# A change to a kernel

A Trainium2 kernel in Tile for eight cores. Each change is traced through the code before it is run; then its result is given, and at the end why.

## The inputs

From the reference program:

~~~python
kernel_name = 'mk_seq_preln_d1_jaxref_r8_9bf31f'
~~~

The reference program's inputs, by name, type and shape, before any split over the cores:

~~~text
L0_attn_hidden_states: bfloat16 [8, 512, 128]
L0_attn_Wq: bfloat16 [128, 512]
L0_attn_Wk: bfloat16 [128, 512]
L0_attn_Wv: bfloat16 [128, 512]
L0_attn_Wbeta: bfloat16 [128, 64]
L0_attn_Wtg: bfloat16 [128, 64]
L0_attn_mode_logits: bfloat16 [8, 8]
L0_attn_log_decay: bfloat16 [8, 8]
L0_attn_omega_log_scale: bfloat16 [8, 8]
L0_attn_Wg: bfloat16 [128, 512]
L0_attn_Wo: bfloat16 [512, 128]
L0_ffn_gate_w: bfloat16 [8, 128]
L0_ffn_w13_weight: bfloat16 [8, 512, 128]
L0_ffn_w2_weight: bfloat16 [8, 128, 256]
~~~

## The kernel

This version passes the check below.

~~~python
import math
from concourse import mybir
import concourse.bass as bass
from concourse.kernels.custom_comms.mesh import tile_mesh_allgather_device, tile_mesh_alltoall_device
F32 = mybir.dt.float32
BF = mybir.dt.bfloat16
I32 = mybir.dt.int32
ALU = mybir.AluOpType
AF = mybir.ActivationFunctionType
AX = mybir.AxisListType
R8 = ("core_a", "core_b", "hbm")
GROUPS = [list(range(8))]
def input_shard_spec():
    return {
        "L0_attn_Wq": (None, R8),
        "L0_attn_Wk": (None, R8),
        "L0_attn_Wv": (None, R8),
        "L0_attn_Wg": (None, R8),
        "L0_attn_Wbeta": (None, R8),
        "L0_attn_Wtg": (None, R8),
        "L0_attn_mode_logits": (R8, None),
        "L0_attn_log_decay": (R8, None),
        "L0_attn_omega_log_scale": (R8, None),
    }
def kernel(tc, ins, outs):
    nc = tc.nc
    class Engine:
        def __init__(self, eng):
            self.eng, self.pin = eng, False
        def __getattr__(self, name):
            call = getattr(self.eng, name)
            def made(*args, **kw):
                ins = call(*args, **kw)
                if self.pin:
                    tc.keep_in_program_order(ins)
                return ins
            return made
    V, A, P, T = Engine(nc.vector), Engine(nc.scalar), Engine(nc.gpsimd), Engine(nc.tensor)
    PE = T
    x_in = ins["L0_attn_hidden_states"]
    out = outs[0]
    from contextlib import ExitStack
    with tc.psum_pool(name="ps", bufs=2) as psp, ExitStack() as stack, ExitStack() as phase:
        BATCH = ((0, 2), (2, 1), (3, 1))
        CST = ("XB0", "XB1", "vsel", "zer", "eps5", "idf", "idb", "mine0", "mine1", "mine2")
        WRK = ("kg", "qg", "Kd", "gC", "PT", "XT", "S0", "S1", "Sg0", "Sg1", "r", "u", "Vn", "gT", "NA", "X", "xtmp", "M")
        pools = {n: stack.enter_context(tc.sbuf_pool(name=n, bufs=b)) for n, b in (("cst", 1), ("wrk", 2))}
        for n, b in (("rcst", 1), ("rwrk", 2)):
            pools[n] = phase.enter_context(tc.sbuf_pool(name=n, bufs=b))
        _nm = [0]
        def ct(shape, dt, name):
            return pools["cst" if name in CST else "rcst"].tile(shape, dt, name=name)
        def wt(shape, dt, tag, bufs=2):
            _nm[0] += 1
            return pools["wrk" if tag in WRK else "rwrk"].tile(shape, dt, name="%s_%d" % (tag, _nm[0]), tag=tag, bufs=bufs)
        PSB = {"a": 2, "b": 1, "c": 2, "d": 2, "e": 1}
        def pt(tag, dt=F32, cols=512):
            _nm[0] += 1
            return psp.tile([128, cols], dt, name="ps%s_%d" % (tag, _nm[0]), tag="ps" + tag, bufs=PSB[tag])
        def mm(o, l, r, start=True, stop=True):
            return PE.matmul(o, l, r, start=start, stop=stop, skip_group_check=True)
        xt = {}
        def load_x(c4):
            t = wt([128, 8, 128], BF, "xt", 1)
            nc.sync.dma_start(out=t[:], in_=x_in[:, c4 * 128:(c4 + 1) * 128, :].rearrange("b t d -> t b d"))
            xt[c4] = t
        Wq = ct([128, 2, 64], BF, "Wq")
        Wk = ct([128, 2, 64], BF, "Wk")
        Wv = ct([128, 64], BF, "Wv")
        Wg = ct([128, 64], BF, "Wg")
        Wgt = ct([128, 16], BF, "Wgt")
        par = ct([128, 24], BF, "par")
        for j, n in enumerate(("mode_logits", "log_decay", "omega_log_scale")):
            nc.scalar.dma_start(out=par[:, j * 8:j * 8 + 8], in_=ins["L0_attn_" + n][0:1, :].to_broadcast([128, 8]))
        load_x(0)
        for w, n in ((Wq, "Wq"), (Wk, "Wk")):
            nc.sync.dma_start(out=w[:, 0, :], in_=ins["L0_attn_" + n][:, :])
            nc.sync.dma_start(out=w[:, 1, :], in_=ins["L0_attn_" + n][:, :])
        nc.sync.dma_start(out=Wv[:], in_=ins["L0_attn_Wv"][:, :])
        nc.sync.dma_start(out=Wg[:], in_=ins["L0_attn_Wg"][:, :])
        nc.scalar.dma_start(out=Wgt[:, 0:8], in_=ins["L0_attn_Wtg"][:, :])
        nc.scalar.dma_start(out=Wgt[:, 8:16], in_=ins["L0_attn_Wbeta"][:, :])
        load_x(1)
        eps6 = ct([128, 1], F32, "eps6")
        P.memset(eps6[:], 1e-6)
        eps5 = ct([128, 1], F32, "eps5")
        P.memset(eps5[:], 1e-5)
        pidx = ct([128, 1], I32, "pidx")
        for q in range(4):
            P.iota(pidx[32 * q:32 * q + 32], pattern=[[0, 1]], base=0, channel_multiplier=1)
        tpi = wt([128, 512], I32, "kg", 8)
        P.iota(tpi[:], pattern=[[1, 512]], base=0, channel_multiplier=0)
        idf = ct([128, 128], F32, "idf")
        P.memset(idf[:], 1.0)
        P.affine_select(out=idf[:], in_=idf[:], pattern=[[-1, 128]], compare_op=ALU.is_equal, fill=0.0, base=0, channel_multiplier=1)
        idb = ct([128, 128], BF, "idb")
        P.tensor_copy(idb[:], idf[:])
        tri = ct([128, 128], F32, "tri")
        P.memset(tri[:], 1.0)
        P.affine_select(out=tri[:], in_=tri[:], pattern=[[1, 128]], compare_op=ALU.is_ge, fill=0.0, base=0, channel_multiplier=-1)
        t4 = tri[:].rearrange("p (a b) -> p a b", a=4)
        P.affine_select(out=t4, in_=t4, pattern=[[-32, 4], [0, 32]], compare_op=ALU.is_ge, fill=0.0, base=0, channel_multiplier=1)
        P.affine_select(out=t4, in_=t4, pattern=[[32, 4], [0, 32]], compare_op=ALU.is_ge, fill=0.0, base=31, channel_multiplier=-1)
        ntri = ct([128, 128], F32, "ntri")
        P.tensor_scalar(ntri[:], tri[:], -1.0, None, op0=ALU.mult)
        perm = ct([128, 2, 2, 32], BF, "perm")
        id4 = idb[:].rearrange("p (a h b) -> p a h b", a=2, h=2)
        P.tensor_copy(perm[:, :, 0, :], id4[:, :, 1, :])
        P.tensor_scalar(perm[:, :, 1, :], id4[:, :, 0, :], -1.0, None, op0=ALU.mult)
        half = ct([128, 128], BF, "half")
        P.memset(half[:], 0.5)
        zer = ct([128, 128], BF, "zer")
        P.memset(zer[:], 0.0)
        selE = []
        for mp2 in range(2):
            s = ct([128, 128], BF, "selE%d" % mp2)[64:72]
            P.memset(s, 1.0)
            s2 = s.rearrange("p (a b) -> p a b", a=2)
            P.affine_select(out=s2, in_=s2, pattern=[[-2, 2], [0, 64]], compare_op=ALU.is_ge, fill=0.0, base=-4 * mp2, channel_multiplier=1)
            P.affine_select(out=s2, in_=s2, pattern=[[2, 2], [0, 64]], compare_op=ALU.is_ge, fill=0.0, base=1 + 4 * mp2, channel_multiplier=-1)
            selE.append(s)
        base = ct([128, 32], BF, "base")
        P.memset(base[:], 0.0)
        bm = base[96:128]
        P.affine_select(out=bm, in_=bm, pattern=[[1, 32]], compare_op=ALU.is_ge, fill=-30000.0, base=0, channel_multiplier=-1)
        RH = [ct([128, 16, 4, 32], BF, "RH%d" % i) for i in range(2)]
        for t in RH:
            for h in range(2):
                d = t[32 * h:32 * h + 32].rearrange("p q c t -> p q (c t)")
                V.tensor_copy(d, idb[32 * h:32 * h + 32, 32 * h:32 * h + 16].unsqueeze(2).to_broadcast([32, 16, 128]))
            V.tensor_copy(t[96:128].rearrange("p q c t -> p (q c) t"), base[96:128, :].unsqueeze(1).to_broadcast([32, 64, 32]))
        LA = ct([128, 16, 128], BF, "LA")
        P.memset(LA[0:64], 0.0)
        sg = ct([128, 128], BF, "sg")
        P.memset(sg[:], 0.0)
        g8 = sg[64:72]
        P.memset(g8, 1.0)
        s4 = g8.rearrange("p (a b) -> p a b", a=4)
        P.affine_select(out=s4, in_=s4, pattern=[[-2, 4], [0, 32]], compare_op=ALU.is_ge, fill=0.0, base=0, channel_multiplier=1)
        P.affine_select(out=s4, in_=s4, pattern=[[2, 4], [0, 32]], compare_op=ALU.is_ge, fill=0.0, base=1, channel_multiplier=-1)
        P.tensor_copy(sg[96:128].rearrange("p (a b) -> p a b", a=4), idb[96:128, 96:128].unsqueeze(1).to_broadcast([32, 4, 32]))
        V.tensor_copy(LA[64:128], sg[64:128].unsqueeze(1).to_broadcast([64, 16, 128]))
        for t in RH:
            V.memset(t[64:96], 0.0)
        RG = {}
        NB = 2
        kqI = []
        for i in range(NB):
            t = ct([128, 33, 64], BF, "kqI%d" % i)
            kqI.append(t)
        def fill_ident():
            for t in kqI:
                for h in range(2):
                    V.tensor_copy(t[64 * h:64 * h + 64, 32, :], idb[64 * h:64 * h + 64, 64 * h:64 * h + 64])
        A.preload_act_table_set("natural_log_exp_and_others")
        def ln_rows(src, dst, nt, order=None):
            st = wt([128, nt, 6], F32, "bst")
            mv = wt([128, nt, 2], F32, "bmv")
            for i in range(nt):
                V.bn_stats(st[:, i, :], src[:, i, :])
            for i in range(nt):
                V.bn_aggr(mv[:, i, :], st[:, i, :])
            with order or ExitStack():
                A.activation(mv[:, :, 1], mv[:, :, 1], AF.Ln, bias=eps5[:])
                A.activation(mv[:, :, 1], mv[:, :, 1], AF.Exp, scale=-0.5)
            for i in range(nt):
                V.tensor_scalar(dst[:, i, :], src[:, i, :], mv[:, i, 0:1], mv[:, i, 1:2], op0=ALU.subtract, op1=ALU.mult)
        def norm_x(c4, late=False):
            xn = wt([128, 8, 128], BF, "xn", 1)
            ln_rows(xt[c4], xn, 8, tc.issue_after(relog.ins) if late and c4 < 2 else None)
            return xn
        normed = {0: norm_x(0)}
        parf = ct([128, 24], F32, "parf")
        V.tensor_copy(parf[:], par[:])
        mx = ct([128, 1], F32, "mx")
        V.tensor_reduce(mx[:], parf[:, 0:8], axis=AX.X, op=ALU.max)
        we = ct([128, 8], F32, "we")
        V.tensor_scalar(we[:], parf[:, 0:8], mx[:], None, op0=ALU.subtract)
        A.activation(we[:], we[:], AF.Exp)
        wsum = ct([128, 1], F32, "wsum")
        V.tensor_reduce(wsum[:], we[:], axis=AX.X, op=ALU.add)
        V.reciprocal(wsum[:], wsum[:])
        V.tensor_scalar(we[:], we[:], wsum[:], 0.125, op0=ALU.mult, op1=ALU.mult)
        vsel = ct([128, 2, 4, 4, 32], BF, "vsel")
        for m in range(8):
            V.tensor_scalar(vsel[:, m // 4, :, m % 4, :], idb[:].rearrange("p (c t) -> p c t", c=4), we[:, m:m + 1], -1.0, op0=ALU.mult, op1=ALU.mult)
        lrho = ct([128, 8], F32, "lrho")
        lt = ct([128, 8], F32, "lt")
        A.activation(lt[:], parf[:, 8:16], AF.Abs)
        A.activation(lt[:], lt[:], AF.Exp, scale=-1.0)
        A.activation(lt[:], lt[:], AF.Ln, bias=1.0)
        V.tensor_scalar(lrho[:], parf[:, 8:16], -1.0, 0.0, op0=ALU.mult, op1=ALU.min)
        V.tensor_tensor(out=lrho[:], in0=lrho[:], in1=lt[:], op=ALU.subtract)
        pf = ct([128, 1], F32, "pf")
        V.tensor_copy(pf[:], pidx[:])
        V.tensor_scalar(pf[:], pf[:], -math.log(10000.0) / 32.0, None, op0=ALU.mult)
        freq = ct([128, 2, 2], F32, "freq")
        for h in range(2):
            sl = slice(64 * h, 64 * h + 64)
            V.tensor_copy(freq[sl], parf[sl, 16:24].rearrange("p (mq mp m2) -> p m2 mp mq", mq=2, mp=2)[:, h])
        A.activation(freq[:], freq[:], AF.Exp, bias=pf[:])
        V.tensor_scalar(freq[:], freq[:], 1.0 / (2.0 * math.pi), None, op0=ALU.mult)
        fr = freq[:].rearrange("p a b -> p (a b)")
        tpf = wt([128, 512], F32, "qg", 9)
        V.tensor_copy(tpf[:], tpi[:])
        cosk = ct([128, 4, 512], BF, "cosk")
        sink = ct([128, 4, 512], BF, "sink")
        MAGIC = 12582912.0
        M4 = [128, 4, 128]
        hs_ = []
        for c4 in range(4):
            ts = slice(c4 * 128, c4 * 128 + 128)
            u = wt(M4, F32, "kg", 8)
            E = V if c4 < 2 else P
            E.tensor_tensor(out=u[:], in0=tpf[:, ts].unsqueeze(1).to_broadcast(M4), in1=fr.unsqueeze(2).to_broadcast(M4), op=ALU.mult)
            n = wt(M4, F32, "qg", 9)
            E.tensor_scalar(n[:], u[:], MAGIC, MAGIC, op0=ALU.add, op1=ALU.subtract)
            E.tensor_tensor(out=u[:], in0=u[:], in1=n[:], op=ALU.subtract)
            h_ = wt(M4, F32, "Kd", 8)
            i1 = A.activation(h_[:], u[:], AF.Sin, scale=math.pi)
            if c4 == 0:
                tc.keep_in_program_order(i1)
            A.activation(sink[:, :, ts], u[:], AF.Sin, scale=2.0 * math.pi)
            hs_.append(h_)
        def trig_cos(c4):
            ts = slice(c4 * 128, c4 * 128 + 128)
            h_ = hs_[c4]
            V.tensor_tensor(out=h_[:], in0=h_[:], in1=h_[:], op=ALU.mult)
            V.tensor_scalar(cosk[:, :, ts], h_[:], -2.0, 1.0, op0=ALU.mult, op1=ALU.add)
        def trig_rest(i):
            trig_cos(i + 1)
        relog = A.preload_act_table_set("natural_log_exp_and_others")
        tc.keep_in_program_order(relog)
        trig_cos(0)
        Vn, gT = {}, {}
        mine = [ct([64, 8, n * 128], BF, "mine%d" % i) for i, (_, n) in enumerate(BATCH)]
        qk = {}
        from contextlib import nullcontext
        def after(c4):
            return tc.issue_after(relog.ins) if c4 < 2 else nullcontext()
        def project(c4):
            if c4 in normed:
                xn = normed.pop(c4)
            else:
                xn = wt([128, 8, 128], BF, "xn", 1)
                st = wt([128, 8, 6], F32, "bst")
                mv = wt([128, 8, 2], F32, "bmv")
                for i in range(8):
                    V.bn_stats(st[:, i, :], xt[c4][:, i, :])
                    if i == 3:
                        yield
                for i in range(8):
                    V.bn_aggr(mv[:, i, :], st[:, i, :])
                with after(c4):
                    A.activation(mv[:, :, 1], mv[:, :, 1], AF.Ln, bias=eps5[:])
                with after(c4):
                    A.activation(mv[:, :, 1], mv[:, :, 1], AF.Exp, scale=-0.5)
                yield
                for i in range(8):
                    V.tensor_scalar(xn[:, i, :], xt[c4][:, i, :], mv[:, i, 0:1], mv[:, i, 1:2], op0=ALU.subtract, op1=ALU.mult)
                    if i == 3:
                        yield
            yield
            xT = wt([128, 8, 128], BF, "xT", 1)
            t1, t2 = ("c", "d") if c4 < 2 else ("a", "b")
            tp = pt("d" if c4 < 2 else "a", BF, 1024)
            for b in range(8):
                T.transpose(tp[:, b * 128:(b + 1) * 128], xn[:, b, :], idb[:])
            A.copy(xT[:].rearrange("p b t -> p (b t)"), tp[:])
            yield
            zp = pt("a")
            for b in range(8):
                mm(zp[:, b * 16:b * 16 + 16], xT[:, b, :], Wgt[:])
            z = zp[:, 0:128]
            ls = wt([128, 128], F32, "ls", 1)
            mn = wt([128, 128], F32, "mn", 1)
            A.activation(ls[:], z, AF.Abs)
            with after(c4):
                A.activation(ls[:], ls[:], AF.Exp, scale=-1.0)
            with after(c4):
                A.activation(ls[:], ls[:], AF.Ln, bias=1.0)
            V.scalar_tensor_tensor(out=mn[:], in0=z, scalar=0.0, in1=ls[:], op0=ALU.min, op1=ALU.subtract)
            mv = mn[:].rearrange("p (b k mq m4) -> p k mq m4 b", b=8, k=2, mq=2)
            gl = wt([128, 2, 4, 2, 8], F32, "gl", 1)
            for mq in range(2):
                V.tensor_tensor(out=gl[:, 0, :, mq, :], in0=mv[:, 0, mq], in1=lrho[:, 4 * mq:4 * mq + 4].unsqueeze(2).to_broadcast([128, 4, 8]), op=ALU.add)
                V.tensor_copy(gl[:, 1, :, mq, :], mv[:, 1, mq])
            g2 = gl[:, 0].rearrange("p a b c -> p (a b c)")
            b2 = gl[:, 1].rearrange("p a b c -> p (a b c)")
            V.tensor_scalar(g2, g2, math.log(1e-6), None, op0=ALU.max)
            yield
            res = {}
            first = True
            for n, W in (("k", Wk), ("q", Wq)):
                kn = wt([128, 8, 128], BF, n + "n", 2)
                ksw = wt([128, 8, 128], BF, n + "sw", 2)
                knf = kn[:].rearrange("p b t -> p (b t)")
                kwf = ksw[:].rearrange("p b t -> p (b t)")
                res[n] = (kn, ksw)
                for h in range(2):
                    cs = slice(512 * h, 512 * h + 512)
                    p1 = pt(t1)
                    mm(p1[:], W[:].rearrange("p a b -> p (a b)"), xT[:, 4 * h:4 * h + 4, :].rearrange("p b t -> p (b t)"))
                    sq = wt([128, 512], BF, "sq", 1)
                    A.activation(sq[:], p1[:], AF.Square)
                    yield
                    if first:
                        first = False
                        gp = pt("b")
                        mm(gp[0:64, 0:128], g2, tri[:])
                        mm(gp[0:64, 128:256], b2, idf[:], True, False)
                        mm(gp[0:64, 128:256], g2, ntri[:], False, True)
                        rh = RG[c4] = RH[c4 % 2]
                        hl = wt([64, 2, 256], BF, "hl", 1)
                        A.copy(hl[:, 0, :], gp[0:64, 0:256])
                        V.tensor_tensor(out=hl[:, 1, :], in0=gp[0:64, 0:256], in1=hl[:, 0, :], op=ALU.subtract)
                        for sp in range(2):
                            nc.sync.dma_start(out=rh[64 + sp:72:2].rearrange("p q c t -> p q (c t)"), in_=hl[:, sp, 0:128])
                        for sp in range(2):
                            for m4 in range(4):
                                src = hl[16 * m4:16 * m4 + 16, sp, 128:256].rearrange("q (c t) -> q c t", c=4)
                                dst = LA[32 * sp:32 * sp + 16, c4 * 4:c4 * 4 + 4, 32 * m4:32 * m4 + 32]
                                nc.sync.dma_start(out=dst, in_=src)
                        yield
                    p2 = pt(t2)
                    mm(p2[:], half[:], sq[:])
                    rn = wt([128, 512], F32, "rn", 1)
                    with after(c4):
                        A.activation(rn[:], p2[:], AF.Ln, bias=eps6[:])
                    with after(c4):
                        A.activation(rn[:], rn[:], AF.Exp, scale=-0.5)
                    V.tensor_tensor(out=knf[:, cs], in0=p1[:], in1=rn[:], op=ALU.mult)
                    yield
                    p3 = pt(t2)
                    mm(p3[:], perm[:].rearrange("p a h b -> p (a h b)"), knf[:, cs])
                    A.copy(kwf[:, cs], p3[:])
                    yield
            qk[c4] = res
            vp = pt("a")
            for b in range(8):
                mm(vp[:, b * 64:b * 64 + 64], xT[:, b, :], Wv[:])
            Vn[c4] = wt([128, 512], BF, "Vn", 4)
            A.copy(Vn[c4][:], vp[:])
            yield
            gq = pt("a")
            for h in range(2):
                mm(gq[64 * h:64 * h + 64, :], Wg[:], xT[:, 4 * h:4 * h + 4, :].rearrange("p b t -> p (b t)"))
            eg = wt([128, 512], F32, "eg", 1)
            A.activation(eg[:], gq[:], AF.Abs)
            with after(c4):
                A.activation(eg[:], eg[:], AF.Exp, scale=-1.0)
            with after(c4):
                A.activation(eg[:], eg[:], AF.Ln, bias=1.0)
            V.scalar_tensor_tensor(out=eg[:], in0=gq[:], scalar=0.0, in1=eg[:], op0=ALU.min, op1=ALU.subtract)
            yield
            gT[c4] = wt([128, 512], BF, "gT", 4)
            with after(c4):
                A.activation(gT[c4][:], eg[:], AF.Exp)
        B4 = [128, 4, 8, 32]
        chunk = {}
        group = {}
        def turn(c):
            c4, ci = c // 4, c % 4
            kq = kqI[c % NB]
            ts = slice(c * 32, c * 32 + 32)
            ab = {}
            for n in ("k", "q"):
                kn, ksw = qk[c4][n]
                a = wt(B4, BF, "ra")
                b_ = wt(B4, BF, "rb")
                kb = kn[:, :, ci * 32:ci * 32 + 32].unsqueeze(1).to_broadcast(B4)
                sb = ksw[:, :, ci * 32:ci * 32 + 32].unsqueeze(1).to_broadcast(B4)
                E = V if c < 4 and n == "k" else P
                E.tensor_tensor(out=b_[:], in0=sb, in1=sink[:, :, ts].unsqueeze(2).to_broadcast(B4), op=ALU.mult)
                V.tensor_tensor(out=a[:], in0=kb, in1=cosk[:, :, ts].unsqueeze(2).to_broadcast(B4), op=ALU.mult)
                ab[n] = (a[:].rearrange("p m b t -> p (m b) t"), b_[:].rearrange("p m b t -> p (m b) t"))
                if n == "k":
                    yield
            V.tensor_tensor(out=kq[:, 0:32, 0:32], in0=ab["k"][0], in1=ab["k"][1], op=ALU.add)
            yield
            P.tensor_tensor(out=kq[:, 0:32, 32:64], in0=ab["q"][0], in1=ab["q"][1], op=ALU.add)
            yield
        def pairs(c):
            c4, ci, g = c // 4, c % 4, c // 2
            kq = kqI[c % NB]
            if c % 2 == 0:
                group[g] = (wt([128, 32, 32], BF, "M", 2), wt([128, 32, 32], BF, "PT", 5))
            M, PT = group[g]
            Eb = wt([128, 32, 32], BF, "Eb", 2)
            dp = pt("b")
            mm(dp[:], LA[:, c, :], RG[c4][:, :, ci, :])
            Dp = wt([128, 16, 32], BF, "Dp", 3)
            A.activation(Dp[:].rearrange("p a t -> p (a t)"), dp[:], AF.Exp)
            D31 = wt([128, 16, 2], BF, "D31")
            V.tensor_copy(D31[:], Dp[:, :, 31:32].to_broadcast([128, 16, 2]))
            yield
            Kd = wt([128, 16, 64], BF, "Kd", 8)
            KV = wt([128, 16, 128], BF, "KV", 1)
            kg = wt([128, 32, 32], BF, "kg", 8)
            qg = wt([128, 32, 32], BF, "qg", 9)
            gC = wt([128, 32], BF, "gC", 10)
            def decay(mp2):
                ep = pt("b")
                mm(ep[:], selE[mp2], RG[c4][64:72, :, ci, :])
                A.activation(Eb[:, mp2 * 16:mp2 * 16 + 16, :].rearrange("p a t -> p (a t)"), ep[:], AF.Exp)
            def products(qd):
                mq, bh = qd // 2, qd % 2
                kp = pt("a")
                k3 = kp[:].rearrange("p (a f) -> p a f", a=4)
                for bb in range(4):
                    for m4 in (0, 1, 2, 3):
                        m2, mp2 = m4 % 2, m4 // 2
                        pr = mp2 * 16 + mq * 8 + bh * 4 + bb
                        hs = slice(64 * m2, 64 * m2 + 64)
                        mm(k3[32 * m4:32 * m4 + 32, bb, :], kq[hs, pr, 0:32], kq[hs, pr:33:32 - pr, :])
                A.copy(KV[:, qd * 4:qd * 4 + 4, :].rearrange("p a f -> p (a f)"), kp[:])
            def scale():
                j = slice((c % 2) * 16, (c % 2) * 16 + 16)
                V.tensor_tensor(out=M[:, j, :], in0=KV[:, :, 0:32], in1=Dp[:], op=ALU.mult)
                V.tensor_tensor(out=PT[:, j, :], in0=KV[:, :, 32:64], in1=Dp[:], op=ALU.mult)
                V.tensor_tensor(out=Kd[:].rearrange("p a (f w) -> p a f w", w=2), in0=KV[:, :, 64:128].rearrange("p a (f w) -> p a f w", w=2),
                                in1=D31[:].unsqueeze(2).to_broadcast([128, 16, 32, 2]), op=ALU.mult)
            products(0)
            yield
            decay(0)
            yield
            products(1)
            yield
            decay(1)
            yield
            products(2)
            yield
            products(3)
            V.tensor_tensor(out=kg[:], in0=kq[:, 0:32, 0:32], in1=Eb[:], op=ALU.mult)
            V.tensor_tensor(out=qg[:], in0=kq[:, 0:32, 32:64], in1=Eb[:], op=ALU.mult)
            V.tensor_copy(gC[:], Eb[:, :, 31])
            yield
            scale()
            chunk[c] = dict(kg=kg, qg=qg, gC=gC, Kd=Kd, PT=PT)
            yield
        def solve(c4):
            NA = wt([128, 32, 32, 2], BF, "NA", 1)
            for w in range(2):
                V.transpose(NA[:, :, :, w], group[2 * c4 + w][0][:].rearrange("p j t -> p t j"))
            X = wt([128, 32, 32, 2], BF, "X", 1)
            V.tensor_scalar(X[:], NA[:], -1.0, None, op0=ALU.mult)
            V.memset(X[:].rearrange("p t s w -> p (t s) w")[:, 0:1024:33, :], 1.0)
            for s in range(1, 31):
                nt = 31 - s
                shp = [128, nt, s, 2]
                tmp = wt([128, 512], BF, "xtmp", 1)
                tv = tmp[:, 0:nt * s * 2].rearrange("p (a b w) -> p a b w", a=nt, w=2)
                V.tensor_tensor(out=tv, in0=NA[:, s + 1:, s:s + 1, :].to_broadcast(shp),
                                in1=X[:, s:s + 1, 0:s, :].to_broadcast(shp), op=ALU.mult)
                V.tensor_tensor(out=X[:, s + 1:, 0:s, :], in0=X[:, s + 1:, 0:s, :], in1=tv, op=ALU.subtract)
            for w in range(2):
                XT = wt([128, 32, 32], BF, "XT", 3)
                V.transpose(XT[:].rearrange("p j t -> p t j"), X[:, :, :, w])
                for k in range(2):
                    chunk[c4 * 4 + 2 * w + k]["XT"] = XT
            yield
        XB = [ct([128, 16, 128], BF, "XB%d" % i) for i in range(2)]
        for t in XB:
            P.memset(t[:], 0.0)
        def spread(c):
            j0 = (c % 2) * 16
            for m4 in range(4):
                qs = slice(32 * m4, 32 * m4 + 32)
                nc.sync.dma_start(out=XB[c % 2][qs, :, 32 * m4:32 * m4 + 32], in_=chunk[c]["XT"][qs, j0:j0 + 16, :])
        state = [None, None]
        psO = [None]
        owed = []
        def step(c):
            if c % 4 < 3:
                spread(c + 1)
            ch = chunk[c]
            c4, ci = c // 4, c % 4
            old = list(state)
            live = old[0] is not None
            rs, us, Sg = [None] * 2, [None] * 2, [None] * 2
            for mq in range(2):
                S = old[mq]
                rp = pt("c")
                r3 = rp[:].rearrange("p (b d) -> p b d", b=8)
                mm(rp[:], vsel[:, mq, ci].rearrange("p a t -> p (a t)"), Vn[c4][:], True, not live)
                if live:
                    for b in range(8):
                        for m4 in range(4):
                            m2, mp2 = m4 % 2, m4 // 2
                            hs = slice(64 * m2, 64 * m2 + 64)
                            mm(r3[32 * m4:32 * m4 + 32, b, :], ch["kg"][hs, mp2 * 16 + mq * 8 + b, :], S[hs, mp2 * 8 + b, :], False, True)
                rs[mq] = wt([128, 8, 64], BF, "r")
                A.activation(rs[mq][:].rearrange("p b d -> p (b d)"), rp[:], AF.Copy, scale=-1.0)
                yield
            while owed:
                owed.pop()()
            if ci == 0:
                psO[0] = pt("e")
                mm(psO[0][:], zer[:], vsel[:, 0].rearrange("p c a t -> p (c a t)"), True, False)
            o3 = psO[0][:].rearrange("p (b t) -> p b t", b=4)
            def from_state():
                for mq in range(2):
                    for b in range(8) if live else ():
                        for mp2 in range(2):
                            mm(o3[64 * (b // 4):64 * (b // 4) + 64, b % 4, ci * 32:ci * 32 + 32], old[mq][:, mp2 * 8 + b, :], ch["qg"][:, mp2 * 16 + mq * 8 + b, :], False, True)
            if c == 15:
                from_state()
            for mq in range(2):
                S = old[mq]
                if live and c < 15:
                    Sg[mq] = wt([128, 16, 64], BF, "Sg%d" % mq, 1)
                    for mp2 in range(2):
                        o = mp2 * 16 + mq * 8
                        P.tensor_tensor(out=Sg[mq][:, mp2 * 8:mp2 * 8 + 8, :], in0=S[:, mp2 * 8:mp2 * 8 + 8, :], in1=ch["gC"][:, o:o + 8].unsqueeze(2).to_broadcast([128, 8, 64]), op=ALU.mult)
                up = pt("c")
                u3 = up[:].rearrange("p (b d) -> p b d", b=8)
                for b in range(8):
                    if ci:
                        mm(u3[:, b, :], XB[c % 2][:, mq * 8 + b, :], rs[mq][:, b, :])
                    else:
                        for m4 in range(4):
                            qs = slice(32 * m4, 32 * m4 + 32)
                            mm(u3[qs, b, :], ch["XT"][qs, mq * 8 + b, :], rs[mq][qs, b, :])
                us[mq] = wt([128, 8, 64], BF, "u", 3)
                A.copy(us[mq][:].rearrange("p b d -> p (b d)"), up[:])
                yield
            for mq in range(2 if c < 15 else 0):
                u = us[mq]
                Sn = state[mq] = wt([128, 16, 64], BF, "S%d" % mq)
                for mp2 in range(2):
                    sp = pt("d")
                    s3 = sp[:].rearrange("p (b d) -> p b d", b=8)
                    if live and c < 12:
                        mm(sp[:], idb[:], Sg[mq][:, mp2 * 8:mp2 * 8 + 8, :].rearrange("p b d -> p (b d)"), True, False)
                    for b in range(8):
                        for m2 in range(2):
                            m4 = mp2 * 2 + m2
                            qs = slice(32 * m4, 32 * m4 + 32)
                            mm(s3[64 * m2:64 * m2 + 64, b, :], ch["Kd"][qs, mq * 8 + b, :], u[qs, b, :], not live or c >= 12, True)
                    if c < 12:
                        A.copy(Sn[:, mp2 * 8:mp2 * 8 + 8, :].rearrange("p b d -> p (b d)"), sp[:])
                    else:
                        V.tensor_tensor(out=Sn[:, mp2 * 8:mp2 * 8 + 8, :], in0=s3, in1=Sg[mq][:, mp2 * 8:mp2 * 8 + 8, :], op=ALU.add)
                yield
            def from_chunk():
                for mq in range(2):
                    j0 = (ci % 2) * 16 + mq * 8
                    for b in range(8):
                        mm(o3[64 * (b // 4):64 * (b // 4) + 64, b % 4, ci * 32:ci * 32 + 32], us[mq][:, b, :], ch["PT"][:, j0 + b, :], False, True)
                if ci == 3:
                    for bh in range(2):
                        hs = slice(64 * bh, 64 * bh + 64)
                        m_, o = (mine[0], c4 * 128) if c4 < 2 else (mine[c4 - 1], 0)
                        V.tensor_tensor(out=m_[:, 4 * bh:4 * bh + 4, o:o + 128], in0=o3[hs], in1=gT[c4][hs, :].rearrange("p (b t) -> p b t", b=4), op=ALU.mult)
            def output():
                from_state()
                from_chunk()
            if c == 15:
                from_chunk()
            else:
                owed.append(output)
        def run(*gens):
            for gen in gens:
                for _ in gen:
                    pass
        run(project(0))
        fill_ident()
        for c in range(4):
            run(turn(c), pairs(c))
            if c == 1:
                trig_rest(0)
        run(project(1), solve(0))
        load_x(2)
        trig_rest(1)
        def some(gen, n):
            for _ in range(n):
                next(gen, None)
        p2 = project(2)
        for c in range(4, 7):
            run(turn(c))
            some(p2, 6)
            run(pairs(c))
        trig_rest(2)
        for c in range(9):
            run(step(c))
            if c == 0:
                run(p2)
                load_x(3)
                p3 = project(3)
            run(turn(c + 7))
            if c in (1, 2, 3, 4):
                some(p3, 5)
            run(pairs(c + 7))
            if c % 4 == 0:
                run(solve(c // 4 + 1))
            if c == 4:
                run(p3)
        phase.close()
        for n, b in (("rcst", 1), ("rwrk", 2)):
            pools[n] = stack.enter_context(tc.sbuf_pool(name="f" + n, bufs=b))
        w13s = ct([128, 32, 128], BF, "w13s")
        w2s = ct([128, 8, 256], BF, "w2s")
        Wo = ct([64, 8, 128], BF, "Wo")
        gws = ct([8, 128], BF, "gws")
        w13T = ct([128, 32, 128], BF, "w13T")
        w2T = ct([128, 8, 2, 128], BF, "w2T")
        gwT = ct([128, 8], F32, "gwT")
        xo = ct([128, 4, 128], BF, "xo")
        nc.sync.dma_start(out=w13s[:], in_=ins["L0_ffn_w13_weight"].rearrange("e (k p) d -> p (e k) d", p=128))
        nc.sync.dma_start(out=w2s[:], in_=ins["L0_ffn_w2_weight"].rearrange("e p i -> p e i"))
        nc.sync.dma_start(out=Wo[:], in_=ins["L0_attn_Wo"].rearrange("(h d) n -> d h n", d=64))
        nc.sync.dma_start(out=gws[:], in_=ins["L0_ffn_gate_w"][:, :])
        pid = nc.sync.partition_id()
        nc.sync.dma_start(out=xo[:], in_=x_in[bass.ds(pid, 1), :, :].rearrange("o (n p) d -> p (o n) d", p=128))
        run(step(9))
        for g in range(4):
            tp = pt("a", BF, 1024)
            for i in range(8):
                T.transpose(tp[:, i * 128:i * 128 + 128], w13s[:, g * 8 + i, :], idb[:])
            A.copy(w13T[:, g * 8:g * 8 + 8, :].rearrange("p a b -> p (a b)"), tp[:])
        run(step(10))
        for g in range(2):
            tp = pt("a", BF, 1024)
            for i in range(8):
                e = g * 4 + i // 2
                T.transpose(tp[:, i * 128:i * 128 + 128], w2s[:, e, (i % 2) * 128:(i % 2) * 128 + 128], idb[:])
            A.copy(w2T[:, g * 4:g * 4 + 4].rearrange("p a k b -> p (a k b)"), tp[:])
        tp = pt("b", BF, 1024)
        T.transpose(tp[:, 0:8], gws[:], idb[0:8, 0:8])
        V.tensor_copy(gwT[:], tp[:, 0:8])
        every = [ct([64, 8, n * 128], BF, "every%d" % i) for i, (_, n) in enumerate(BATCH)]
        yall = [ct([128, 8, n * 128], BF, "yall%d" % i) for i, (_, n) in enumerate(BATCH)]
        x1 = ct([128, 4, 128], F32, "x1")
        xn2 = ct([128, 4, 128], F32, "xn2")
        x2f = ct([128, 512], F32, "x2f")
        x2b = ct([128, 512], BF, "x2b")
        cb = ct([128, 4, 8], F32, "cb")
        yo = [ct([128, n * 128], BF, "yo%d" % i) for i, (_, n) in enumerate(BATCH)]
        act = ct([128, 8, 2, 512], BF, "act")
        nhalf = ct([128, 2], F32, "nhalf")
        P.memset(nhalf[:], -0.5)
        los = {}
        for E in (4, 8):
            los[E] = ct([128, E, E], F32, "lo%d" % E)
            P.memset(los[E][:], 1.0)
            P.affine_select(out=los[E][:], in_=los[E][:], pattern=[[1, E], [-1, E]], compare_op=ALU.is_gt, fill=0.0, base=0, channel_multiplier=0)
        def ahead(src, E, nn, name):
            sh = [128, nn, E, E]
            a = src.unsqueeze(2).to_broadcast(sh)
            b = src.unsqueeze(3).to_broadcast(sh)
            gt = ct(sh, F32, name + "gt")
            eq = ct(sh, F32, name + "eq")
            for n in range(nn):
                V.tensor_tensor(out=eq[:, n], in0=a[:, n], in1=b[:, n], op=ALU.is_equal)
                V.tensor_tensor(out=gt[:, n], in0=a[:, n], in1=b[:, n], op=ALU.is_gt)
                V.tensor_tensor(out=eq[:, n], in0=eq[:, n], in1=los[E][:], op=ALU.mult)
            V.tensor_tensor(out=gt[:], in0=gt[:], in1=eq[:], op=ALU.add)
            return gt
        def front(h):
            n0, nn = BATCH[h]
            ns, cs = slice(n0, n0 + nn), slice(n0 * 128, (n0 + nn) * 128)
            w = nn * 128
            ta, tb = ("c", "d") if h == 2 else ("a", "b")
            ap_ = pt(ta)
            for n in range(nn):
                for hd in range(8):
                    wo = mm(ap_[:, n * 128:n * 128 + 128], every[h][:, hd, n * 128:n * 128 + 128], Wo[:, hd, :], hd == 0, hd == 7)
            V.tensor_tensor(out=x1[:, ns].rearrange("p a b -> p (a b)"), in0=ap_[:, 0:w], in1=xo[:, ns].rearrange("p a b -> p (a b)"), op=ALU.add)
            st = wt([128, nn, 6], F32, "bst")
            mv = wt([128, nn, 2], F32, "bmv")
            for n in range(nn):
                V.bn_stats(st[:, n, :], x1[:, n0 + n, :])
            for n in range(nn):
                V.bn_aggr(mv[:, n, :], st[:, n, :])
            V.tensor_scalar(mv[:, :, 1], mv[:, :, 1], 1e-5, None, op0=ALU.add)
            P.tensor_tensor(out=mv[:, :, 1], in0=mv[:, :, 1], in1=nhalf[:, 0:nn], op=ALU.pow)
            for n in range(nn):
                V.tensor_scalar(xn2[:, n0 + n, :], x1[:, n0 + n, :], mv[:, n, 0:1], mv[:, n, 1:2], op0=ALU.subtract, op1=ALU.mult)
            tp2 = pt(tb)
            for n in range(nn):
                T.transpose(tp2[:, n * 128:n * 128 + 128], xn2[:, n0 + n, :], idf[:])
            V.tensor_copy(x2f[:, cs], tp2[:, 0:w])
            A.copy(x2b[:, cs], tp2[:, 0:w])
            lp = pt(ta)
            for n in range(nn):
                mm(lp[:, n * 8:n * 8 + 8], x2f[:, (n0 + n) * 128:(n0 + n) * 128 + 128], gwT[:])
            l3 = lp[:, 0:nn * 8].rearrange("p (n e) -> p n e", n=nn)
            mx4 = ct([128, nn], F32, "mx%d" % h)
            V.tensor_reduce(mx4[:], l3, axis=AX.X, op=ALU.max)
            lg = ct([128, nn, 8], F32, "lg%d" % h)
            V.tensor_copy(lg[:], l3)
            gs = ct([128, nn, 4], F32, "gs%d" % h)
            V.tensor_reduce(gs[:], l3.rearrange("p n (g e) -> p n g e", g=4), axis=AX.X, op=ALU.max)
            sc = ct([128, nn, 8], F32, "sc%d" % h)
            V.tensor_tensor(out=sc[:], in0=lg[:], in1=mx4[:].unsqueeze(2).to_broadcast([128, nn, 8]), op=ALU.subtract)
            A.activation(sc[:], sc[:], AF.Tanh, scale=0.5)
            ga = ahead(gs[:], 4, nn, "gr%d" % h)
            grk = ct([128, nn, 4], F32, "grk%d" % h)
            V.tensor_reduce(grk[:], ga[:], axis=AX.X, op=ALU.add)
            ea = ahead(lg[:], 8, nn, "er%d" % h)
            den = ct([128, nn, 8], F32, "den%d" % h)
            V.tensor_scalar(den[:], sc[:], -1.0, 1.0, op0=ALU.mult, op1=ALU.add)
            V.reciprocal(den[:], den[:])
            V.scalar_tensor_tensor(out=sc[:], in0=sc[:], scalar=1.0, in1=den[:], op0=ALU.add, op1=ALU.mult)
            kp = ct([128, nn, 8], F32, "kp%d" % h)
            V.tensor_scalar(kp[:].rearrange("p n (g i) -> p (n g) i", g=4), grk[:].rearrange("p n g -> p (n g)").unsqueeze(2).to_broadcast([128, nn * 4, 2]), 1.5, None, op0=ALU.is_lt)
            for n in range(nn):
                V.tensor_tensor(out=ea[:, n], in0=ea[:, n], in1=kp[:, n:n + 1, :].to_broadcast([128, 8, 8]), op=ALU.mult)
            V.tensor_tensor(out=sc[:], in0=sc[:], in1=kp[:], op=ALU.mult)
            erk = ct([128, nn, 8], F32, "erk%d" % h)
            V.tensor_reduce(erk[:], ea[:], axis=AX.X, op=ALU.add)
            V.scalar_tensor_tensor(out=sc[:], in0=erk[:], scalar=1.5, in1=sc[:], op0=ALU.is_lt, op1=ALU.mult)
            sm = ct([128, nn], F32, "sm%d" % h)
            V.tensor_reduce(sm[:], sc[:], axis=AX.X, op=ALU.add)
            V.reciprocal(sm[:], sm[:])
            V.tensor_tensor(out=cb[:, ns], in0=sc[:], in1=sm[:].unsqueeze(2).to_broadcast([128, nn, 8]), op=ALU.mult)
            return wo
        def experts(h):
            n0, nn = BATCH[h]
            cs = slice(n0 * 128, (n0 + nn) * 128)
            w = nn * 128
            ne = 512 // w
            tu, ty = ("d", "c") if h == 2 else ("a", "b")
            for e0 in range(0, 8, ne):
                for k in range(2):
                    gp = pt("a")
                    for i in range(ne):
                        mm(gp[:, i * w:i * w + w], w13T[:, (e0 + i) * 4 + k, :], x2b[:, cs])
                    sg = wt([128, ne, w], BF, "sgl", 6)
                    A.activation(sg[:].rearrange("p e w -> p (e w)"), gp[:, 0:ne * w], AF.Silu)
                    upp = pt(tu)
                    for i in range(ne):
                        mm(upp[:, i * w:i * w + w], w13T[:, (e0 + i) * 4 + 2 + k, :], x2b[:, cs])
                    V.tensor_tensor(out=act[:, e0:e0 + ne, k, cs], in0=upp[:, 0:ne * w].rearrange("p (e w) -> p e w", e=ne), in1=sg[:], op=ALU.mult)
            yield
            for n in range(nn):
                acc = [x1[:, n0 + n, :], None]
                for e0 in (0, 4):
                    yp = pt(ty)
                    for i in range(4):
                        for k in range(2):
                            mm(yp[:, i * 128:i * 128 + 128], act[:, e0 + i, k, (n0 + n) * 128:(n0 + n) * 128 + 128], w2T[:, e0 + i, k, :], k == 0, k == 1)
                    for i in range(4):
                        j = i % 2
                        a = wt([128, 128], F32, "acc%d" % j)
                        ys, wgt = yp[:, i * 128:i * 128 + 128], cb[:, n0 + n, e0 + i:e0 + i + 1]
                        if acc[j] is None:
                            V.tensor_scalar(a[:], ys, wgt, None, op0=ALU.mult)
                        else:
                            V.scalar_tensor_tensor(out=a[:], in0=ys, scalar=wgt, in1=acc[j], op0=ALU.mult, op1=ALU.add)
                        acc[j] = a[:]
                V.tensor_tensor(out=yo[h][:, n * 128:n * 128 + 128], in0=acc[0], in1=acc[1], op=ALU.add)
            tile_mesh_allgather_device(tc, yall[h][:], yo[h][:], "R p c -> S p R c", replica_groups=GROUPS)
            for n in range(nn):
                nc.sync.dma_start(out=out[:, (n0 + n) * 128:(n0 + n) * 128 + 128, :].rearrange("r p d -> p r d"), in_=yall[h][:, :, n * 128:n * 128 + 128])
            yield
        def swap(h):
            tile_mesh_alltoall_device(tc, every[h][:], mine[h][:], "R p S c -> S p R c", replica_groups=GROUPS)
        swap(0)
        run(step(11))
        front(0)
        run(step(12))
        swap(1)
        run(experts(0))
        run(step(13))
        front(1)
        run(step(14), step(15))
        swap(2)
        e1 = experts(1)
        next(e1)
        wo = front(2)
        with tc.issue_after(wo.ins):
            run(e1)
        run(experts(2))
~~~

## The check

Each version is built for the chip and then run in the instruction-level simulator with its race detector on. The run must end, and the outputs must be finite and agree with the reference within bounds. A version can fail by a data race, a semaphore race, a deadlock, NaN or inf, wrong values, a read of memory that it has not written, or a refusal by the build. The simulator fills memory that was never written with NaN and refuses most reads of bytes that still belong to an earlier tile. Tile gives a tile its slot at its first write; tiles of one tag take their slots in the order in which the code first writes them, while other ready work may be reordered; a deadlock over slots is found when the kernel is built. The race detector takes semaphore waits and drains, with what follows from them, as order. Queue order serves between TensorE's matmuls and transposes, except in the row-tile case below; on another engine it does not order a compute instruction's write after an earlier compute instruction's read, whatever the distance. It also counts as data races, when nothing orders them, two engines on one PSUM bank and 32-partition quadrant, reads included; two matmuls from different row tiles of one tiling mode into one bank and quadrant; and two Pool instructions in which different Q7 cores both read or both write the same 16 partitions, the cores being counted from each operand's start partition. A wait on an engine's compute instruction covers its earlier compute instructions. Most reads of SBUF or PSUM bytes last written under another tensor's name are refused, padding included.

## Change 1, to the kernel above

~~~diff
--- before.py
+++ after.py
@@ -618,7 +618,6 @@
             for i in range(8):
                 T.transpose(tp[:, i * 128:i * 128 + 128], w13s[:, g * 8 + i, :], idb[:])
             A.copy(w13T[:, g * 8:g * 8 + 8, :].rearrange("p a b -> p (a b)"), tp[:])
-        run(step(10))
         for g in range(2):
             tp = pt("a", BF, 1024)
             for i in range(8):
@@ -757,18 +756,17 @@
         def swap(h):
             tile_mesh_alltoall_device(tc, every[h][:], mine[h][:], "R p S c -> S p R c", replica_groups=GROUPS)
         swap(0)
+        run(step(10))
+        front(0)
         run(step(11))
-        front(0)
+        run(experts(0))
         run(step(12))
         swap(1)
-        run(experts(0))
         run(step(13))
         front(1)
-        run(step(14), step(15))
+        run(step(14))
+        run(experts(1))
+        run(step(15))
         swap(2)
-        e1 = experts(1)
-        next(e1)
-        wo = front(2)
-        with tc.issue_after(wo.ins):
-            run(e1)
+        front(2)
         run(experts(2))
~~~

### Trace

**1. The diff in order.**
- Hunk 1 removes `run(step(10))` between the w13 and w2 transposes. It touches tags psc, psd, pse and r, u, S0/S1, Sg0/Sg1, XB[1].
- Hunk 2 puts step(10) after `swap(0)`, then `front(0)`, step(11), `experts(0)`, step(12), `swap(1)`, step(13), `front(1)`, step(14), a whole `experts(1)`, step(15), `swap(2)`, `front(2)`, `experts(2)`. The split run of `e1` and `tc.issue_after(wo.ins)` go away.
- No tile, shape, pool or index is altered.

**2. Is each `mine` buffer full before its swap?** Output of chunk c is pushed on `owed` and popped by `owed.pop()()` in step c+1. mine[0] gets c4=0 from c=3 (popped in step 4) and c4=1 from c=7 (popped in step 8), at offsets 0 and 128 of 256 columns. Both precede swap(0). mine[1] is c4=2, from c=11, popped in step(12); swap(1) follows it directly. mine[2] is c4=3, from c=15, where `from_chunk()` runs inside the step; swap(2) follows. All three hold.

**3. Is each `every` buffer filled before its reader?** front(0) reads every[0] after swap(0), front(1) reads every[1] after swap(1), front(2) reads every[2] after swap(2). experts(h) reads x2b, cb and x1 of its own columns: experts(0) after front(0), experts(1) after front(1), experts(2) last. w13T, w2T and gwT are written before swap(0). xo is loaded before step(9).

**4. Does the recurrence keep its order?** Steps still run 9, 10, 11, …, 15. Step(10) emits spread(11) into XB[1]; step(11) emits none; step(12) emits spread(13). XT of chunks 12 to 15 comes from solve(3), run at c=8. kg, qg, Kd, PT and gC of chunk 15 are written by pairs(15), also before. The closure of step(9) keeps its own `o3`, `old` and `us`; psO changes only at c=12, after the pop of chunk 11's output.

**5. Can the u slots block?** u has 3 slots. Step(9) leaves two for `owed`; step(10) pops that output before it writes its first u. The same count holds at 11 to 15. front and experts allocate only bst, bmv, sgl and acc0/acc1 from the other pool, so the new gaps between steps add no holder.

**6. PSUM tags.** Banks: a 2, b 1, c 2, d 2, e 1, total 8. Steps use c, d and e. front(0), experts(0), front(1) and experts(1) use a and b. front(2) uses c and d, after step(15); experts(2) uses a, d and c. For pse, one slot: chunk 11's output reads it in step(12) before the next `pt("e")`. In experts(1), ne=4: each k trip takes two a tiles, one read by Silu, one by the multiply; each is freed by code already written. Every release precedes the next request in code order, so no slot cycle appears.

**7. Does removing step(10) join the transposes badly?** Six successive `pt("a", BF, 1024)` tiles use two slots, 2048 bytes each, one bank. Each is evacuated by its own `A.copy`. Different live tiles have different banks.

**8. Was the removed `issue_after` a guard?** It hung TensorE work of the second half of experts(1) behind front(2)'s last Wo matmul. That half reads act, w2T, cb and x1, none written by front(2) in the same columns: x1 slices are 2 and 3. Its data dependencies remain tracked; only queue placement is lost. acc0/acc1 and yo[1] carry their own dependencies.

**9. Collectives.** The order becomes alltoall 0, allgather 0, alltoall 1, allgather 1, alltoall 2, allgather 2, the same on all eight cores. Previously it was alltoall 0, alltoall 1, allgather 0, alltoall 2, allgather 1, allgather 2. Buffers are distinct per h. Could the output DMA on `nc.sync`, waiting for allgather 0, hold spread(13) behind it for ever? Allgather 0 needs only yo[0] from the peers, which depends on nothing from step(12). The earlier version likewise placed step(13)'s spread(14) behind it. The bodies of the two collective helpers are not printed, so their semaphores stay unjudged.

**10. Engine legality.** No instruction is new; activation functions Silu, Tanh and Copy are merely reordered, and the Trainium skill says the compiler back end places a table load before each activation that needs one.

**11. Weighing.** The riskiest place is swap(1) against mine[1], closed by `while owed: owed.pop()()` in step(12) just before it. A remaining risk is the unseen collective code under the new interleaving. No fault was found; the forecast is a pass.

Verdict before the run: it passes the check (chance of passing: 88 in 100).

### Result

The version passed the check.

## Why change 1 passed

A near version read memory that it had not written, or went out of bounds:

~~~text
concourse.bass_interp.WorkerFailure: Worker process crashed during simulation: 1 (exit code 1), 5 (exit code 1), 7 (exit code 1)
Worker 1 raised RuntimeError: Attempt to read data for sbuf tensor mine1_299 (id: 62) accessed memory that's uninitialized
(The other workers' errors are in this exception's `raised`, and on stderr.)
~~~

From that version to this one:

~~~diff
--- before.py
+++ after.py
@@ -760,11 +760,12 @@
         front(0)
         run(step(11))
-        swap(1)
         run(experts(0))
         run(step(12))
+        swap(1)
+        run(step(13))
         front(1)
-        run(step(13))
+        run(step(14))
         run(experts(1))
-        run(step(14), step(15))
+        run(step(15))
         swap(2)
         front(2)
~~~

The easiest place to break was the fill of `mine[1]` before its exchange. Its only writer is chunk 11's output: `m_, o = (mine[0], c4 * 128) if c4 < 2 else (mine[c4 - 1], 0)` with c4=2. `step(11)` does not run that write. It ends with `owed.append(output)`, and `while owed: owed.pop()()` runs it in `step(12)`. Here `swap(1)` comes after `run(step(12))`, so the alltoall reads a written tile.

The near version called `swap(1)` straight after `run(step(11))`, while the output was still owed. Its message says that a read of `mine1_299` "accessed memory that's uninitialized". That is the tile named `mine1`, and the differing lines move `swap(1)` below `run(step(12))`. The deciding rule comes from the code (the deferred write) and from the stated check (unwritten memory may as a rule not be read). Dependency tracking cannot order a read after a write that the code issues later.

The other exchanges hold too. `mine[0]` is complete after `step(8)`. `mine[2]` is filled inside `step(15)`, where `if c == 15:` calls `from_chunk()` at once, and `swap(2)` follows. Each `front(h)` comes after its `swap(h)`, and each `experts(h)` after its `front(h)`. No chip run of this version is shown.

The trace in hindsight. The forecast was right. Step 2 decided it: chunk 11's output is "popped in step(12); swap(1) follows it directly", and step 11 named that same place as the riskiest, which the near version's message confirms. Recounted: the PSUM tags add up to 2+1+2+2+1 = 8 banks, the transposes use 4+2 = 6 `psa` tiles, and both collective orders in step 9 match the code. Step 9 left the bodies of the two collective helpers unjudged, since they are not printed; the pass settles in the simulator that the new interleaving is accepted, as it does for the dropped `tc.issue_after(wo.ins)` of step 8.

To carry over. When a collective is moved among pipeline steps whose output is deferred, find the step that actually pops the write into its source buffer, and check that the collective is called after that step and not merely after the step that computed the chunk.
